# A change to a kernel

A Trainium2 kernel in Tile. Each change is traced through the code before it is run; then its result is given, and at the end why.

## The inputs

The reference program's inputs, by name, type and shape:

~~~text
L0_attn_hidden_states: float32 [1, 2048, 512]
L0_attn_q_w: float32 [512, 512]
L0_attn_q_b: float32 [512]
L0_attn_k_w: float32 [512, 512]
L0_attn_k_b: float32 [512]
L0_attn_v_w: float32 [512, 512]
L0_attn_v_b: float32 [512]
L0_attn_o_w: float32 [512, 512]
L0_attn_o_b: float32 [512]
L0_ffn_sw1: float32 [256, 512]
L0_ffn_swg: float32 [256, 512]
L0_ffn_sw2: float32 [512, 256]
L0_ffn_rw1: float32 [16, 256, 128]
L0_ffn_rwg: float32 [16, 256, 128]
L0_ffn_rw2: float32 [16, 128, 256]
L0_ffn_Wg: float32 [16, 512]
L0_ffn_Wdown: float32 [128, 512]
L0_ffn_Wup: float32 [512, 128]
L0_ffn_biases: float32 [16]
L1_attn_w_qkv: float32 [512, 1536]
L1_attn_w_out: float32 [512, 512]
L1_attn_q_gamma: float32 [32]
L1_attn_k_gamma: float32 [32]
L1_ffn_w_router: float32 [512]
L1_ffn_wq: float32 [512, 2048]
L1_ffn_bq: float32 [2048]
L1_ffn_wk: float32 [512, 1024]
L1_ffn_bk: float32 [1024]
L1_ffn_wv: float32 [512, 1024]
L1_ffn_bv: float32 [1024]
L1_ffn_wo: float32 [2048, 512]
L1_ffn_w_gate: float32 [512, 2048]
L1_ffn_w_up: float32 [512, 2048]
L1_ffn_w_down: float32 [2048, 512]
L1_ffn_ln1_w: float32 [512]
L1_ffn_ln2_w: float32 [512]
~~~

## The kernel

This version passes the check below. Parts that the changes do not touch are left out, as marked.

~~~python
import math
from contextlib import ExitStack
import numpy as np
import concourse.bass as bass
import concourse.tile as tile
from concourse import mybir
from concourse._compat import with_exitstack
from concourse.masks import make_block_diagonal, make_identity
F32 = mybir.dt.float32
BF16 = mybir.dt.bfloat16
AF = mybir.ActivationFunctionType
ALU = mybir.AluOpType
AX = mybir.AxisListType
PSUM = bass.MemoryType.PSUM
P = 128
T = 2048
NT = T // P
D = 512
NC = D // P
HEADS, HD = 16, 32
TB = 512
NTB = T // TB
# ... lines 23 to 25 left out
K2 = T // 8
# ... lines 27 to 31 left out
def two_layer_kernel(ctx: ExitStack, tc: tile.TileContext, a: dict, out: bass.AP):
    nc = tc.nc
    V, S, G, PE = nc.vector, nc.scalar, nc.gpsimd, nc.tensor
    cpool = ctx.enter_context(tc.tile_pool(name="consts", bufs=1))
    keep = ctx.enter_context(tc.tile_pool(name="keep", bufs=1))
    def const(shape, name, pool=cpool, dtype=F32):
        return pool.tile(shape, dtype, tag=name, name=name)
# ... lines 39 to 41 left out
    G.memset(eps5, 1e-5)
    eps_h = const([P, 1], "eps_h")
    G.memset(eps_h, HD * 1e-6)
    eps_d = const([P, 1], "eps_d")
    G.memset(eps_d, D * 1e-6)
    eps6 = const([P, 1], "eps6")
    G.memset(eps6, 1e-6)
    score = const([P, NT], "score", keep)
    mv2 = const([P, NT, 2], "mv2", keep)
    xn_d = tc.dram_tile([T, D], F32, name="xn_d")
    res_d = tc.dram_tile([T, D], F32, name="res_d")
    def load(eng, dst, src):
        eng.dma_start(out=dst, in_=src)
    def layernorm_stats(pool, dst, src, name):
        st = pool.tile([P, 6], F32, tag="bnst", name=name)
        V.bn_stats(out=st, in_=src)
        V.bn_aggr(out=dst, in_=st)
    def rsqrt_into(dst, var, eps, scale=1.0):
        S.activation(dst, var, AF.Sqrt, bias=eps, scale=scale)
        V.reciprocal(dst, dst)
    def normed(b, xr, pool):
        rs = pool.tile([P, 4], F32, tag="rs2", name=f"rs2_{b}")
        rsqrt_into(rs, mv2[:, 4 * b : 4 * b + 4, 1], eps5)
        for i in range(4):
            t = 4 * b + i
            xt, rows = xr[i], slice(t * P, (t + 1) * P)
            xn = pool.tile([P, D], F32, tag="xn2", name=f"xn2_{t}")
            V.tensor_scalar(xn, xt, mv2[:, t, 0:1], rs[:, i : i + 1], ALU.subtract, ALU.mult)
            load(nc.sync, xn_d[rows, :], xn)
            sj = pool.tile([P, D], F32, tag="sj", name=f"sj_{t}", bufs=1)
            V.scalar_tensor_tensor(
                sj, xn, 1.0, wr, ALU.mult, ALU.mult, accum_out=score[:, t : t + 1]
# ... lines 74 to 81 stand in the diff
    def vcopy(o, i):
        V.tensor_copy(o, i)
    def scopy(o, i):
        S.copy(o, i)
    wq_in = ExitStack()
    wq_pool = wq_in.enter_context(tc.tile_pool(name="wqp", bufs=1, side="right"))
    w_qk = const([P, NC, 2 * D], "w_qk", wq_pool)
    w_d = tc.dram_tile([E, T], F32, name="w_d")
    with ExitStack() as l0:
        xp = l0.enter_context(tc.tile_pool(name="xp", bufs=1, side="right"))
        w0 = l0.enter_context(tc.tile_pool(name="w0", bufs=1))
        def weight(name, shape, src, pool=w0):
            t = const(shape, name, pool)
            load(nc.sync, t, src)
# ... lines 96 to 99 left out
        with ExitStack() as p1:
            w1 = p1.enter_context(tc.tile_pool(name="w1", bufs=1))
            wk1 = p1.enter_context(tc.tile_pool(name="wk1", bufs=2))
            ps_kv = p1.enter_context(tc.tile_pool(name="ps_kv", bufs=1, space=PSUM))
            ps1 = p1.enter_context(tc.tile_pool(name="ps1", bufs=2, space=PSUM))
            kc = "(c p) o -> p c o"
            x = {}
            def load_x(t):
                x[t] = wk1.tile([P, D], F32, tag="x", name=f"x_{t}", bufs=8)
                load(nc.sync, x[t], a["x"][t * P : (t + 1) * P, :])
# ... lines 110 to 112 left out
            kb = weight("kb", [P, D], a["k_b"].partition_broadcast(P), w1)
# ... lines 114 to 121 left out
            make_block_diagonal(nc, bmask, HD)
            tie = const([P, E, E], "tie", w1)
            G.memset(tie, 1.0)
            G.affine_select(
                out=tie, in_=tie, pattern=[[1, E], [-1, E]], compare_op=ALU.is_gt, fill=0.0,
                base=0, channel_multiplier=0,
# ... lines 128 to 191 left out
                pk = ps1.tile([P, D], F32, tag="mm", name=f"pk_{t}")
# ... lines 193 to 196 left out
                pv = ps1.tile([P, D], F32, tag="mm", name=f"pv_{t}")
# ... lines 198 to 211 left out
                pg = ps1.tile([P, E], F32, tag="tr", name=f"pg_{t}")
# ... lines 213 to 222 left out
            for g in range(NC):
                V.tensor_tensor(bd[:, g, :], kv[g][:, 0:P], bmask, ALU.mult)
                ks = wk1.tile([P, 1], F32, tag="ks", name=f"ks_{g}")
# ... lines 226 to 234 left out
                wp = ps1.tile([E, TB], F32, tag="tr", name=f"wp_{q}")
# ... lines 236 to 242 left out
        with ExitStack() as p3:
            wk = p3.enter_context(tc.tile_pool(name="wk3", bufs=2, reuse_waits="tile"))
            ps_acc = p3.enter_context(
                tc.tile_pool(name="ps_acc", bufs=1, space=PSUM, reuse_waits="tile")
            )
            ps = p3.enter_context(tc.tile_pool(name="ps3", bufs=7, space=PSUM, reuse_waits="tile"))
            def mm(name):
                return ps.tile([P, TB], F32, tag="mm", name=name)
# ... lines 251 to 255 left out
            class Head:
# ... lines 257 to 284 left out
                def latent(self):
                    b = self.b
                    pl = mm(f"pl_{b}")
# ... lines 288 to 304 left out
                def steps(self):
                    last = self.projected(0)
# ... lines 307 to 309 left out
                    for g in range(1, NC):
# ... lines 311 to 313 left out
                        last = this
# ... lines 315 to 322 left out
            for b in range(NTB):
# ... lines 324 to 329 left out
                acc = ps_acc.tile([P, TB], F32, tag="acc", name=f"acc_{b}")
                for e in range(E):
# ... lines 332 to 336 left out
                    for j in range(2):
                        hb = slice(j * P, (j + 1) * P)
                        pg = mm(f"eg_{b}_{e}_{j}")
                        PE.matmul(pg, rwgT[:, e, hb], xl, start=True, stop=True)
                        pa = mm(f"ea_{b}_{e}_{j}")
                        PE.matmul(pa, rw1T[:, e, hb], xw, start=True, stop=True)
                        h = wk.tile([P, TB], F32, tag="h", name=f"h_{b}_{e}_{j}", bufs=3)
                        glu(pa, pg, h, f"e{b}_{e}_{j}")
                        PE.matmul(
                            acc, rw2T[:, j, e, :], h,
# ... lines 347 to 351 left out
                scopy(accT, acc)
                xr = []
                for i in range(TB // P):
                    t = b * (TB // P) + i
                    xr.append(wk.tile([P, D], F32, tag="xr", name=f"xr_{t}", bufs=4))
                    load(nc.sync, xr[i], res_d[t * P : (t + 1) * P, :])
                for i in range(TB // P):
                    t = b * (TB // P) + i
                    tok = slice(i * P, (i + 1) * P)
                    po = mm(f"po_{b}_{i}")
                    for g in range(NC):
                        PE.matmul(po, atT[:, g, tok], o_wT[:, g, :], start=g == 0, stop=False)
                    for j in range(2):
                        PE.matmul(po, sh[:, j, tok], sw2T[:, j, :], start=False, stop=False)
                    PE.matmul(po, accT[:, tok], WuT, start=False, stop=True)
                    V.tensor_tensor(xr[i], po, xr[i], ALU.add)
                    layernorm_stats(wk, mv2[:, t, :], xr[i], f"st2_{t}")
                normed(b, xr, wk)
    l1 = ctx.enter_context(tc.tile_pool(name="l1", bufs=1, reuse_waits="tile"))
    ident_b = const([P, P], "ident_b", l1, BF16)
    vcopy(ident_b, ident)
    mask = const([P, 3, P], "mask", l1)
    maskT = const([P, 2, P], "maskT", l1)
    mask_b = const([P, 3, P], "mask_b", l1, BF16)
    for m in (mask, maskT):
        G.memset(m, 0.0)
    for m, step, mult in (
        (mask[:, 0, :], 1, -1), (mask[:, 2, :], -1, 1), (maskT[:, 0, :], -1, 1), (maskT[:, 1, :], 1, -1)
    ):
        G.affine_select(
            out=m, in_=m, pattern=[[step, P]], compare_op=ALU.is_ge, fill=NEG, base=0,
            channel_multiplier=mult,
        )
    vcopy(mask_b, mask)
    ones_b = const([P, P], "ones_b", l1, BF16)
    G.memset(ones_b, 1.0)
    ones_f = const([P, HD], "ones_f", l1)
    G.memset(ones_f, 1.0)
    idx = const([P, 2], "idx", l1, mybir.dt.int32)
    gate = const([P, 2], "gate", l1)
# ... lines 392 to 397 stand in the diff
    negT = const([P, NC, T], "negT", qkv, BF16)
    parts = []
    for n in range(2):
# ... lines 401 to 407 stand in the diff
        mx = wk.tile([P, NC, 4, 3], F32, tag="mx", name=f"mx_{i}")
        for g in range(NC):
            lo = 0
            for c in range(nch):
                w = nb // nch + (c < nb % nch)
# ... lines 413 to 440 stand in the diff
        pn = parts[i % 2]
        vcopy(pn[:, :, :, 0], nm)
        V.tensor_tensor(pn[:, :, :, 1], nm, pn[:, :, :, 0], ALU.subtract)
        tn = ps_t.tile([P, NC, P], BF16, tag=ttag, name=f"tn_{i}")
        for g in range(NC):
            PE.transpose(tn[:, g, :], pn[:, g].rearrange("p h d -> p (h d)"), ident_b)
        scopy(negT[:, :, i * P : (i + 1) * P], tn)
    class Steps:
        def __init__(self, tiles, rate, **kw):
            self.tiles, self.kw = list(tiles), kw
            self.steps, self.now, self.rate, self.owed = iter(()), -1, rate, 0.0
            self.busy = False
        def some(self, below=NT):
            self.owed += self.rate
            while self.owed >= 1.0 - 1e-6:
                if not self.one(below):
                    self.owed = 0.0
                else:
                    self.owed -= 1.0
        def one(self, below=NT):
            while self.now < below:
                if next(self.steps, False) is not False:
                    return True
                self.busy = False
                if not self.tiles or self.tiles[0] >= below:
                    return False
                self.now, self.busy = self.tiles.pop(0), True
                self.steps = maxima(self.now, **self.kw)
            return False
        def left(self):
            return self.tiles or self.busy
        def upto(self, below):
            while self.one(below):
                pass
    def rows_of(j):
        return bass.IndirectOffsetOnAxis(ap=idx[:, j : j + 1], axis=0)
    def gather(dst, src, j):
        G.indirect_dma_start(out=dst, out_offset=None, in_=src[:, :], in_offset=rows_of(j))
    tight = dict(space=PSUM, reuse_waits="tile")
    with ExitStack() as p4:
        w4 = p4.enter_context(tc.tile_pool(name="w4", bufs=1, side="right", reuse_waits="tile"))
# ... lines 482 to 490 stand in the diff
            xnq[t] = xq.tile([P, D], F32, tag="xn", name=f"xnq_{t}")
            load(nc.sync, xnq[t], xn_d[t * P : (t + 1) * P, :])
        load_xn(0)
        load(nc.sync, w_v, a["w_qkv"][:, 2 * D : 3 * D].rearrange("(c p) o -> p c o", p=P))
        load_xn(1)
        cosg = const([P, NT, 2, HD], "cosg", w4)
        sing = const([P, NT, 2, HD], "sing", w4)
        gam = const([P, 2, 2, HD], "gam", w4)
        HH = HD // 2
        for tab, src in ((cosg, "cos1"), (sing, "sin1")):
            load(S, tab[:, :, 0, :], a[src])
        for j, n in enumerate(("q_gamma", "k_gamma")):
            load(S, gam[:, 0, j, :], a[n].partition_broadcast(P))
            load(S, gam[:, 1, j, 0:HH], a[n][HH:HD].partition_broadcast(P))
            load(S, gam[:, 1, j, HH:HD], a[n][0:HH].partition_broadcast(P))
        V.tensor_scalar_mul(gam[:, :, 1, :], gam[:, :, 1, :], math.sqrt(HD))
        for h, tab in enumerate((cosg, sing)):
            for j in (1, 0):
                G.tensor_tensor(
                    tab[:, :, j, :], tab[:, :, 0, :],
                    gam[:, h, j].unsqueeze(1).to_broadcast([P, NT, HD]), ALU.mult,
                )
        def turned(t):
            xn = xnq.pop(t)
            if t + 2 < NT:
                load_xn(t + 2)
            xnt = wk.tile([P, NC, P], F32, tag="xnt", name=f"xnt_{t}")
            transpose4(ps_t, lambda c: xn[:, c * P : (c + 1) * P], xnt, f"tr2_{t}", scopy)
            return xnt
        def normed_qk(t, pp):
            qk = wk.tile([P, 2, HEADS, HD], F32, tag="qk", name=f"qk_{t}")
            t1 = wk.tile([P, 2, HEADS, HD], F32, tag="t1", name=f"t1_{t}", bufs=1)
            rr = wk.tile([P, 2, HEADS], F32, tag="rr", name=f"rr_{t}")
            for j in range(2):
                S.activation(t1[:, j].rearrange("p h d -> p (h d)"), pp[j], AF.Square)
            V.tensor_reduce(rr, t1, AX.X, ALU.add)
            rsqrt_into(rr, rr, eps_h)
            for j in range(2):
                V.tensor_tensor(
                    qk[:, j], pp[j].rearrange("p (h d) -> p h d", d=HD),
                    rr[:, j].unsqueeze(2).to_broadcast([P, HEADS, HD]), ALU.mult,
                )
            V.tensor_tensor(
                t1, qk, cosg[:, t].unsqueeze(2).to_broadcast([P, 2, HEADS, HD]), ALU.mult
            )
            t2 = wk.tile([P, 2, HEADS, HD], F32, tag="t2", name=f"t2_{t}", bufs=1)
            for lo, s0 in ((0, HH), (HH, 0)):
                V.tensor_tensor(
                    t2[:, :, :, lo : lo + HH], qk[:, :, :, s0 : s0 + HH],
                    sing[:, t, :, lo : lo + HH].unsqueeze(2).to_broadcast([P, 2, HEADS, HH]),
                    ALU.mult,
# ... lines 542 to 554 stand in the diff
            G.affine_select(
                out=before, in_=before, pattern=[[-1, P]], compare_op=ALU.is_gt, fill=0.0,
                base=0, channel_multiplier=1,
            )
            after = const([P, P], "after", r5)
            G.memset(after, 1.0)
            G.affine_select(
                out=after, in_=after, pattern=[[1, P]], compare_op=ALU.is_gt, fill=0.0,
                base=0, channel_multiplier=-1,
# ... lines 564 to 572 stand in the diff
            vcopy(tokc[:, :, 1], score)
            srow = const([P, T], "srow", r5)
            for q in range(NT // 4):
                tp = ps_t.tile([P, 4 * P], F32, tag="tr", name=f"srow_{q}")
                for i in range(4):
                    t = 4 * q + i
                    PE.transpose(
                        tp[:, i * P : (i + 1) * P], score[:, t : t + 1].to_broadcast([P, P]), ident
                    )
                scopy(srow[:, q * 4 * P : (q + 1) * 4 * P], tp)
                yield
            cnt = const([P, NT, 3], "cnt", r5)
            G.memset(cnt, 0.0)
            for t in range(NT):
                own = score[:, t : t + 1]
                j1 = wk.tile([P, T], F32, tag="j1", name=f"j1_{t}", bufs=1)
                if t > 0:
                    V.tensor_scalar(
                        j1[:, 0 : t * P], srow[:, 0 : t * P], own, None, ALU.is_ge, ALU.add,
                        accum_out=cnt[:, t, 0:1],
                    )
                if t < NT - 1:
                    V.tensor_scalar(
                        j1[:, (t + 1) * P : T], srow[:, (t + 1) * P : T], own, None, ALU.is_gt,
                        ALU.add, accum_out=cnt[:, t, 1:2],
# ... lines 598 to 600 left out
                V.scalar_tensor_tensor(j2, mine, own, before, ALU.is_equal, ALU.mult)
                V.scalar_tensor_tensor(
                    j2, mine, own, j2, ALU.is_gt, ALU.add, accum_out=cnt[:, t, 2:3]
                )
                yield
            sel = const([P, NT], "sel", r5)
            V.tensor_reduce(sel, cnt, AX.X, ALU.add)
            V.tensor_scalar(sel, sel, K2 - 0.5, None, ALU.is_lt)
            inc = const([P, NT], "inc", r5)
            V.tensor_tensor_scan(inc, ones[:, 0:NT], sel, 0.0, ALU.mult, ALU.add)
            V.tensor_tensor(inc, inc, sel, ALU.subtract)
# ... lines 612 to 636 stand in the diff
            for j in range(3):
                pj = ps.tile([P, D], F32, tag="pj", name=f"p{j}_{t}")
                for c in range(NC):
# ... lines 640 to 671 stand in the diff
            return t
        lnw = const([P, 2, NC], "lnw", f5)
        delta = const([P, 2, D], "delta", f5)
        load(S, lnw[:, 0, :], a["ln1_w"])
        load(S, lnw[:, 1, :], a["ln2_w"])
        def rms_norm_T(src, which, name):
            hT = wk.tile([P, NC, K2], F32, tag="hT", name=f"hT_{name}", bufs=1)
            for j in range(2):
                ss = wk.tile([P, 1], F32, tag="ss", name=f"ss_{name}_{j}")
                h = wk.tile([P, D], F32, tag="hn", name=f"hn_{name}_{j}", bufs=1)
# ... lines 682 to 688 stand in the diff
                    hT[:, :, j * P : (j + 1) * P], tp,
                    lnw[:, which].unsqueeze(2).to_broadcast([P, NC, P]), ALU.mult,
                )
            return hT
        def project(hT, wt, j, bias, dst, name):
            pj = ps.tile([P, D], F32, tag="mm", name=name)
            for c in range(NC):
# ... lines 696 to 701 stand in the diff
        k2T = const([P, NKV2, K2], "k2T", f5)
        v2 = const([P, 2, NKV2 * HD2], "v2", f5)
        HH2 = HD2 // 2
        def rope_project(w_in, b_in, ch, dst, name):
            cs = slice(ch * D, (ch + 1) * D)
            wt = stream(w_in[:, cs], f"{name}w_{ch}")
            bt = wk.tile([P, D], F32, tag="bt", name=f"{name}b_{ch}")
            load(nc.sync, bt, b_in[cs].partition_broadcast(P))
            for j in range(2):
                qv = wk.tile([P, NHC, HD2], F32, tag="qv", name=f"{name}v_{ch}_{j}", bufs=1)
                project(hT, wt, j, bt, qv.rearrange("p h d -> p (h d)"), f"{name}p_{ch}_{j}")
                cos = rope2[:, j, 0:HH2].unsqueeze(1)
                sin = rope2[:, j, HH2:P].unsqueeze(1)
                r1 = wk.tile([P, NHC, HD2], F32, tag="r1", name=f"{name}r1_{ch}_{j}", bufs=1)
                r2 = wk.tile([P, NHC, HD2], F32, tag="r2", name=f"{name}r2_{ch}_{j}", bufs=1)
                half = [P, NHC, HH2]
                lo, hi = slice(0, HH2), slice(HH2, HD2)
                for s in (lo, hi):
                    V.tensor_tensor(r1[:, :, s], qv[:, :, s], cos.to_broadcast(half), ALU.mult)
                V.tensor_tensor(r2[:, :, lo], qv[:, :, hi], sin.to_broadcast(half), ALU.mult)
                V.tensor_tensor(r2[:, :, hi], qv[:, :, lo], sin.to_broadcast(half), ALU.mult)
# ... lines 723 to 730 stand in the diff
        for ch in range(NKV2 * HD2 // D):
            cs = slice(ch * D, (ch + 1) * D)
            wt = stream(a["wv"][:, cs], f"v2w_{ch}")
            bt = wk.tile([P, D], F32, tag="bt", name=f"v2b_{ch}")
            load(nc.sync, bt, a["bv"][cs].partition_broadcast(P))
            for j in range(2):
                project(hT, wt, j, bt, v2[:, j, cs], f"v2p_{ch}_{j}")
        oT = f5.tile([P, NH2, K2], F32, tag="big", name="oT")
        def queries(ch):
            q2T = wk.tile([P, NHC, K2], F32, tag="q2T", name=f"q2T_{ch}")
            rope_project(a["wq"], a["bq"], ch, q2T, "q2")
            return q2T
        def attend(ch, q2T):
            rep = NH2 // NKV2
# ... lines 745 to 756 stand in the diff
                    pr[:, :, :n], pS[:, :, :n], 1.0 / math.sqrt(HD2),
                    mask[:, 2 - j : 3, :].rearrange("p b k -> p (b k)").unsqueeze(1)
                    .to_broadcast([P, NHC, n]), ALU.mult, ALU.add,
                )
                V.tensor_reduce(mx[:, 0, :], pr[:, :, :n], AX.X, ALU.max, negate=True)
                for hl in range(NHC):
                    S.activation(
                        pr[:, hl, :n], pr[:, hl, :n], AF.Exp, bias=mx[:, 0, hl : hl + 1],
                        accum_out=mx[:, 1, hl : hl + 1],
                    )
                V.reciprocal(mx[:, 1, :], mx[:, 1, :])
                V.tensor_tensor(
                    pr[:, :, :n], pr[:, :, :n],
                    mx[:, 1, :].unsqueeze(2).to_broadcast([P, NHC, n]), ALU.mult,
                )
                pT = []
# ... lines 773 to 780 stand in the diff
                    kvh = (ch * NHC + h0) // rep
                    for b in range(j + 1):
                        PE.matmul(
                            po[:, h0 : h0 + rep, :].rearrange("p h q -> p (h q)"),
                            v2[:, b, kvh * HD2 : (kvh + 1) * HD2],
# ... lines 786 to 791 stand in the diff
            q2T = queries(ch)
            if waiting is not None:
                attend(*waiting)
            waiting = (ch, q2T)
        attend(*waiting)
        pa = [ps.tile([P, D], F32, tag="mm", name=f"pao_{j}") for j in range(2)]
        for ch in range(NH2 // NC):
            wt = stream(a["wo"][ch * D : (ch + 1) * D, :], f"wo_{ch}")
            for i in range(NC):
                h = ch * NC + i
                for j in range(2):
                    PE.matmul(
# ... lines 804 to 809 stand in the diff
        hT = rms_norm_T(xs, 1, "b")
        NFC = INTER // D
        act = f5.tile([P, INTER // P, K2], F32, tag="big", name="act")
        for ch in range(NFC):
            cs = slice(ch * D, (ch + 1) * D)
            wg = stream(a["w_gate"][:, cs], f"wg_{ch}")
            wu = stream(a["w_up"][:, cs], f"wu_{ch}")
            for i in range(NC):
                fs = slice(i * P, (i + 1) * P)
# ... lines 819 to 827 stand in the diff
        pm = [ps.tile([P, D], F32, tag="mm", name=f"pm_{j}") for j in range(2)]
        for ch in range(NFC):
            wd = stream(a["w_down"][ch * D : (ch + 1) * D, :], f"wd_{ch}")
            for i in range(NC):
                f = ch * NC + i
                for j in range(2):
                    PE.matmul(
# ... lines 835 to 840 stand in the diff
            G.indirect_dma_start(
                out=res_d[:, :], out_offset=rows_of(j), in_=delta[:, j, :], in_offset=None,
                compute_op=ALU.add,
            )
    wo_pool = ctx.enter_context(tc.tile_pool(name="wo_pool", bufs=1, reuse_waits="tile"))
    w_out = const([P, NC, D], "w_out", wo_pool)
    load(S, w_out, a["w_out"].rearrange("(c p) o -> p c o", p=P))
    v = const([P, NT, D], "v", wo_pool)
    for t in range(NT):
        load(nc.sync, v[:, t, :], v_d[t * P : (t + 1) * P, :])
    pt = ctx.enter_context(tc.tile_pool(name="pt", bufs=6, reuse_waits="tile"))
    acc_pool = ctx.enter_context(tc.tile_pool(name="acc_pool", bufs=2, reuse_waits="tile"))
    wk = ctx.enter_context(tc.tile_pool(name="wk7", bufs=2, reuse_waits="tile"))
    ps_s = ctx.enter_context(tc.tile_pool(name="ps_s", bufs=3, **tight))
    ps_v = ctx.enter_context(tc.tile_pool(name="ps_v7", bufs=1, **tight))
    QT = 4
    def units(Q):
        one = [
            (kb, max(QT * Q, kb), min(QT * Q + QT - 1, kb + NWB - 1))
            for kb in range(max(0, QT * Q - NWB + 1), QT * Q + QT)
        ]
        whole = [[u] for u in one if u[2] - u[1] == QT - 1]
        part = [u for u in one if u[2] - u[1] < QT - 1]
        tails = [u for u in part if u[1] == QT * Q]
        heads = {u[1]: u for u in part if u[1] > QT * Q}
# ... lines 866 to 889 stand in the diff
        causal = unit[-1][1] == unit[-1][0]
        spots = []
        if edge and causal and len(unit) == 2:
            spots = [(unit[0][2], 0, 2)]
# ... lines 894 to 913 stand in the diff
        load(nc.sync, res, res_d[rows, :])
        po = ps_s.tile([P, D], F32, tag="s", name=f"po_{i}")
        for g in range(NC):
            PE.matmul(
                po, aT[:, g, j0 : j0 + P], w_out[:, g, :], start=g == 0, stop=g == NC - 1
            )
        o = wk.tile([P, D], F32, tag="o", name=f"o_{i}")
        V.tensor_tensor(o, po, res, ALU.add)
        load(nc.sync, out[rows, :], o)
    class Group:
        def __init__(self, Q, g, aT):
            self.Q, self.g, self.aT, self.us = Q, g, aT, units(Q)
            self.av = self.sm = None
            self.acc = []
        def summed(self, n):
            if (self.Q, self.g) == (NT // QT - 1, NC - 1):
                return n >= len(self.us) - 2
            return n % 3 == 2 and self.Q > 0
        def values(self, n, got):
            Q, g, unit = self.Q, self.g, self.us[n]
            if n == 0:
                self.av = ps_v.tile([P, QT * P], F32, tag="av", name=f"av_{Q}_{g}")
            q0, o = unit[0][1] * P, QT * Q * P
            for kb, t0, t1 in unit:
                for h in range(4):
                    hs = slice((4 * g + h) * HD, (4 * g + h + 1) * HD)
                    PE.matmul(
                        self.av[h * HD : (h + 1) * HD, t0 * P - o : (t1 + 1) * P - o],
                        v[:, kb, hs], got[h // 2][:, h % 2, t0 * P - q0 : (t1 + 1) * P - q0],
                        start=n == 0, stop=n == len(self.us) - 1 and kb == unit[-1][0],
                        skip_group_check=True,
                    )
            if n == len(self.us) - 1:
                scopy(self.aT[:, g, :], self.av)
        def sums(self, got, q0, q1, last):
            first = self.sm is None
            if first:
                self.sm = ps_v.tile([P, QT * P], F32, tag="sm", name=f"sm_{self.Q}_{self.g}")
            for h in range(4):
                PE.matmul(
                    self.sm[h * HD : (h + 1) * HD, q0:q1], ones_f,
                    got[h // 2][:, h % 2, : q1 - q0], start=first, stop=last,
                    skip_group_check=True,
                )
        def gathered(self, n, got):
            unit, o = self.us[n], QT * self.Q * P
            q0, q1 = unit[0][1] * P - o, (unit[-1][2] + 1) * P - o
            if n == 0:
                self.acc = got
# ... lines 963 to 969 stand in the diff
            Q, g, aT = self.Q, self.g, self.aT
            yield
            self.sums(self.acc, 0, QT * P, True)
            rec = wk.tile([P, QT * P], F32, tag="rec", name=f"rec_{Q}_{g}")
            scopy(rec, self.sm)
            for j in range(QT):
                js = slice(j * P, (j + 1) * P)
                V.reciprocal(rec[:, js], rec[:, js])
                V.tensor_tensor(aT[:, g, js], aT[:, g, js], rec[:, js], ALU.mult)
# ... lines 979 to 1001 stand in the diff
                            pass
                        ending = pending[0].ending()
                next(ending, None)
                pending = (group, n, got)
    group.values(*pending[1:])
    group.gathered(*pending[1:])
    for _ in ending:
        pass
    for _ in group.ending():
# ... lines 1011 to 1015 left out
def _layouts(inputs):
    g = {k: np.asarray(w) for k, w in inputs.items()}
    a0, f0, a1, f1 = "L0_attn_", "L0_ffn_", "L1_attn_", "L1_ffn_"
    d = {"x": g[a0 + "hidden_states"].reshape(T, D)}
    for n in "qkvo":
        d[n + "_wT"] = g[f"{a0}{n}_w"].T
        d[n + "_b"] = g[f"{a0}{n}_b"]
    d["q_b"] = d["q_b"].reshape(NC, P).T
    d["sw1T"], d["swgT"], d["sw2T"] = (g[f0 + n].T for n in ("sw1", "swg", "sw2"))
    d["rw1T"], d["rwgT"], d["rw2T"] = (g[f0 + n].transpose(2, 0, 1) for n in ("rw1", "rwg", "rw2"))
    d["WgT"], d["WdT"], d["WuT"] = (g[f0 + n].T for n in ("Wg", "Wdown", "Wup"))
# ... lines 1027 to 1031 left out
    for n in ("ln1_w", "ln2_w"):
        d[n] = g[f1 + n].reshape(NC, P).T
    cos, sin = _rope(T, HD)
    d["cos1"] = np.concatenate([cos, cos], 1)
    d["sin1"] = np.concatenate([-sin, sin], 1)
    d["rope2"] = np.concatenate(_rope(T, HD2), 1)
    for n in ("cos1", "sin1"):
        d[n] = d[n].reshape(NT, P, HD).transpose(1, 0, 2)
    return {k: np.ascontiguousarray(w) for k, w in d.items()}
def kernel(**inputs):
# ... lines 1042 to 1050 left out
    out = nc.dram_tensor("out_0", (T, D), F32, kind="ExternalOutput").ap()
# ... lines 1052 to 1055 left out
~~~

## The check

Each version is built for the chip and then run in the instruction-level simulator with its race detector on. The run must end, and the outputs must be finite and agree with the reference within bounds. A version can fail by a data race, a semaphore race, a deadlock, NaN or inf, wrong values, a read of memory that it has not written, or a refusal by the build. The simulator fills memory that was never written with NaN and refuses most reads of bytes that still belong to an earlier tile. Tile gives a tile its slot at its first write; tiles of one tag take their slots in the order in which the code first writes them, while other ready work may be reordered; a deadlock over slots is found when the kernel is built.

## Change 1, to the kernel above

~~~diff
--- before.py
+++ after.py
@@ -74,8 +74,8 @@
             )
             G.tensor_tensor(xt, xt, xn, ALU.add)
             load(nc.sync, res_d[rows, :], xt)
-    def transpose4(pool, src_of, dst, name, copy):
-        tp = pool.tile([P, NC, P], F32, tag="tr", name=name)
+    def transpose4(pool, src_of, dst, name, copy, tag="tr"):
+        tp = pool.tile([P, NC, P], F32, tag=tag, name=name)
         for c in range(NC):
             PE.transpose(tp[:, c, :], src_of(c), ident)
         copy(dst, tp)
@@ -392,6 +392,7 @@
     xs = const([P, 2, D], "xs", l1)
     rope2 = const([P, 2, P], "rope2", l1)
     v_d = tc.dram_tile([T, D], F32, name="v_d")
+    list_d = tc.dram_tile([K2 + T, 2], F32, name="list_d")
     qkv = ctx.enter_context(tc.tile_pool(name="qkv", bufs=1, reuse_waits="tile"))
     qT = const([P, NC, T], "qT", qkv)
     kT = const([P, NC, T], "kT", qkv)
@@ -401,7 +402,7 @@
         pn = const([P, NC, 4, HD], f"parts{n}", l1, BF16)
         G.memset(pn, 0.0)
         parts.append(pn)
-    def maxima(i, wk, ps_a, tag, ps_t, ttag):
+    def maxima(i, wk, ps_a, ps_t, ttag):
         nb = min(i + 1, NWB)
         kb0 = i + 1 - nb
         nch = -(-nb // 4)
@@ -413,28 +414,23 @@
                 ks = slice((kb0 + lo) * P, (kb0 + lo + w) * P)
                 edge = nb == NWB and c == 0
                 last = c == nch - 1
-                for hp in (1, 0):
-                    pS = ps_a.tile([P, 2, 4 * P], F32, tag=tag, name=f"pa_{i}_{g}_{c}_{hp}")
-                    for hh in range(2):
-                        r = slice((2 * hp + hh) * HD, (2 * hp + hh + 1) * HD)
+                pS = ps_a.tile([P, 4, 4 * P], F32, tag="a", name=f"pa_{i}_{g}_{c}")
+                for h in range(4):
+                    r = slice(h * HD, (h + 1) * HD)
+                    PE.matmul(
+                        pS[:, h, : w * P], qT[r, g, i * P : (i + 1) * P], kT[r, g, ks],
+                        start=True, stop=not (edge or last),
+                    )
+                for h in range(4):
+                    if edge:
+                        PE.matmul(pS[:, h, 0:P], ident_b, mask_b[:, 0, :], start=False, stop=True)
+                    if last:
                         PE.matmul(
-                            pS[:, hh, : w * P], qT[r, g, i * P : (i + 1) * P],
-                            kT[r, g, ks], start=True, stop=not (edge or last),
+                            pS[:, h, (w - 1) * P : w * P], ident_b, mask_b[:, 2, :],
+                            start=False, stop=True,
                         )
-                    for hh in range(2):
-                        if edge:
-                            PE.matmul(
-                                pS[:, hh, 0:P], ident_b, mask_b[:, 0, :], start=False, stop=True
-                            )
-                        if last:
-                            PE.matmul(
-                                pS[:, hh, (w - 1) * P : w * P], ident_b, mask_b[:, 2, :],
-                                start=False, stop=True,
-                            )
-                    V.tensor_reduce(
-                        mx[:, g, 2 * hp : 2 * hp + 2, c], pS[:, :, : w * P], AX.X, ALU.max
-                    )
-                    yield
+                V.tensor_reduce(mx[:, g, :, c], pS[:, :, : w * P], AX.X, ALU.max)
+                yield
                 lo += w
         nm = wk.tile([P, NC, 4], F32, tag="nm", name=f"nm_{i}")
         V.tensor_reduce(nm, mx[:, :, :, :nch], AX.X, ALU.max, negate=True)
@@ -482,9 +478,9 @@
         xq = p4.enter_context(tc.tile_pool(name="xq", bufs=3, side="right", reuse_waits="tile"))
         r5 = p4.enter_context(tc.tile_pool(name="r5", bufs=1, side="right", reuse_waits="tile"))
         wk = p4.enter_context(tc.tile_pool(name="wk4", bufs=2, side="right", reuse_waits="tile"))
-        ps_t = p4.enter_context(tc.tile_pool(name="ps_t4", bufs=2, **tight))
-        ps = p4.enter_context(tc.tile_pool(name="ps4", bufs=4, **tight))
-        ps_r = p4.enter_context(tc.tile_pool(name="ps_r", bufs=1, **tight))
+        ps_a = p4.enter_context(tc.tile_pool(name="ps_a4", bufs=1, **tight))
+        ps = p4.enter_context(tc.tile_pool(name="ps4", bufs=3, **tight))
+        ps_t = p4.enter_context(tc.tile_pool(name="ps_t4", bufs=1, **tight))
         w_v = const([P, NC, D], "w_v", w4)
         xnq = {}
         def load_xn(t):
@@ -542,13 +538,12 @@
                 )
             V.tensor_tensor(qk, t1, t2, ALU.add)
             return qk
-        def turned_qk(t, qk):
-            for j, (dst, cp) in enumerate(((qT, scopy), (kT, vcopy))):
-                transpose4(
-                    ps_t,
-                    lambda g: qk[:, j, 4 * g : 4 * g + 4, :].rearrange("p h d -> p (h d)"),
-                    dst[:, :, t * P : (t + 1) * P], f"trqk_{t}_{j}", cp,
-                )
+        def turned_qk(t, qk, j):
+            dst, cp = ((qT, scopy), (kT, vcopy))[j]
+            transpose4(
+                ps_t, lambda g: qk[:, j, 4 * g : 4 * g + 4, :].rearrange("p h d -> p (h d)"),
+                dst[:, :, t * P : (t + 1) * P], f"trqk_{t}_{j}", cp,
+            )
         def routing():
             before = const([P, P], "before", r5)
             G.memset(before, 1.0)
@@ -564,9 +559,6 @@
             )
             ones = const([P, P], "ones", r5)
             G.memset(ones, 1.0)
-            places = const([P, K2], "places", r5)
-            G.iota(places, pattern=[[1, K2]], base=0, channel_multiplier=0,
-                   allow_small_or_imprecise_dtypes=True)
             tokc = const([P, NT, 2], "tokc", r5)
             G.iota(tokc[:, :, 0], pattern=[[P, NT]], base=0, channel_multiplier=1,
                    allow_small_or_imprecise_dtypes=True)
@@ -612,25 +604,30 @@
             pl = ps_t.tile([P, NT], F32, tag="tr", name="pplace")
             PE.matmul(pl, after, sel, start=True, stop=False)
             PE.matmul(pl, ones, inc, start=False, stop=True)
-            pos = const([P, NT], "pos", r5)
-            V.scalar_tensor_tensor(pos, pl, 1.0, sel, ALU.add, ALU.mult)
-            V.tensor_scalar_add(pos, pos, -1.0)
+            pos = const([P, NT, 3], "pos", r5)
+            V.tensor_scalar_add(pos[:, :, 1], tokc[:, :, 0], float(K2))
+            V.tensor_tensor(pos[:, :, 2], pl, pos[:, :, 1], ALU.subtract)
+            V.tensor_tensor(pos[:, :, 2], pos[:, :, 2], sel, ALU.mult)
+            V.tensor_tensor(pos[:, :, 0], pos[:, :, 2], pos[:, :, 1], ALU.add)
+            place = const([P, NT], "place", r5, mybir.dt.int32)
+            vcopy(place, pos[:, :, 0])
             yield
+            for t in range(NT):
+                G.indirect_dma_start(
+                    out=list_d[:, :],
+                    out_offset=bass.IndirectOffsetOnAxis(ap=place[:, t : t + 1], axis=0),
+                    in_=tokc[:, t, :], in_offset=None,
+                )
+            st = const([P, 2, 2], "st", r5)
+            load(nc.sync, st, list_d[0:K2, :].rearrange("(j p) c -> p j c", p=P))
+            vcopy(idx, st[:, :, 0])
+            S.activation(gate, st[:, :, 1], AF.Sigmoid)
             for j in range(2):
-                pi = ps_t.tile([P, 2], F32, tag="tr", name=f"pi{j}")
-                for t in range(NT):
-                    hot = wk.tile([P, P], F32, tag="hot", name=f"hot_{j}_{t}")
-                    V.tensor_scalar(
-                        hot, places[:, j * P : (j + 1) * P], pos[:, t : t + 1], None, ALU.is_equal
-                    )
-                    PE.matmul(pi, hot, tokc[:, t, :], start=t == 0, stop=t == NT - 1)
-                st = wk.tile([P, 2], F32, tag="st", name=f"gst_{j}")
-                vcopy(st, pi)
-                vcopy(idx[:, j : j + 1], st[:, 0:1])
-                S.activation(gate[:, j : j + 1], st[:, 1:2], AF.Sigmoid)
-                yield
+                gather(xs[:, j, :], xn_d, j)
+                gather(rope2[:, j, :], a["rope2"], j)
+            yield
         route = routing()
-        early = Steps(range(NT // 2 + 1), 2.6, wk=wk, ps_a=ps_r, tag="row", ps_t=ps_t, ttag="tr")
+        early = Steps(range(NT // 2), 1.1, wk=wk, ps_a=ps_a, ps_t=ps_t, ttag="tr")
         xnt, last_qk = turned(0), None
         for t in range(NT):
             pp = []
@@ -640,32 +637,30 @@
                     w = w_v[:, c, :] if j == 2 else w_qk[:, c, j * D : (j + 1) * D]
                     PE.matmul(pj, xnt[:, c, :], w, start=c == 0, stop=c == NC - 1)
                 pp.append(pj)
-                if j == 0 and last_qk is not None:
-                    turned_qk(t - 1, last_qk)
-                early.some(min(t, NT // 2 + 1))
+                if j < 2 and last_qk is not None:
+                    turned_qk(t - 1, last_qk, j)
+                if j == 2 and t < NT - 1:
+                    xnt = turned(t + 1)
+                early.some(min(t if j else t - 1, NT // 2))
             vt = wk.tile([P, D], F32, tag="vt", name=f"vt_{t}")
             scopy(vt, pp[2])
             load(nc.sync, v_d[t * P : (t + 1) * P, :], vt)
-            if t < NT - 1:
-                xnt = turned(t + 1)
             last_qk = normed_qk(t, pp)
             next(route, None)
             next(route, None)
-        turned_qk(NT - 1, last_qk)
-        early.upto(NT // 2 + 1)
+        for j in range(2):
+            turned_qk(NT - 1, last_qk, j)
+        early.upto(NT // 2)
         for _ in route:
             pass
-        for j in range(2):
-            gather(xs[:, j, :], xn_d, j)
-            gather(rope2[:, j, :], a["rope2"], j)
     wq_in.close()
     with ExitStack() as p5:
         f5 = p5.enter_context(tc.tile_pool(name="f5", bufs=1, side="right", reuse_waits="tile"))
         fw = p5.enter_context(tc.tile_pool(name="fw", bufs=5, side="right", reuse_waits="tile"))
         wk = p5.enter_context(tc.tile_pool(name="wk6", bufs=2, side="right", reuse_waits="tile"))
+        ps_a = p5.enter_context(tc.tile_pool(name="ps_a6", bufs=1, **tight))
         ps = p5.enter_context(tc.tile_pool(name="ps6", bufs=4, **tight))
-        ps_s = p5.enter_context(tc.tile_pool(name="ps_s6", bufs=1, **tight))
-        ps_t = p5.enter_context(tc.tile_pool(name="ps_t6", bufs=2, **tight))
+        late = Steps(range(NT // 2, NT), 0.9, wk=wk, ps_a=ps_a, ps_t=ps, ttag="mm")
         def stream(src, name):
             t = fw.tile([P, NC, D], F32, tag="fw", name=name)
             load(nc.sync, t, src.rearrange("(c p) o -> p c o", p=P))
@@ -682,7 +677,7 @@
                 S.activation(h, src[:, j, :], AF.Square, accum_out=ss)
                 rsqrt_into(ss, ss, eps_d)
                 V.tensor_scalar(h, src[:, j, :], ss, math.sqrt(D), ALU.mult, ALU.mult)
-                tp = ps_t.tile([P, NC, P], F32, tag="tr", name=f"trh_{name}_{j}")
+                tp = ps.tile([P, NC, P], F32, tag="mm", name=f"trh_{name}_{j}")
                 for c in range(NC):
                     PE.transpose(tp[:, c, :], h[:, c * P : (c + 1) * P], ident)
                 V.tensor_tensor(
@@ -696,6 +691,8 @@
                 PE.matmul(
                     pj, hT[:, c, j * P : (j + 1) * P], wt[:, c, :], start=c == 0, stop=c == NC - 1
                 )
+                if c % 2:
+                    late.some()
             V.tensor_tensor(dst, pj, bias, ALU.add)
         hT = rms_norm_T(xs, 0, "a")
         NHC = D // HD2
@@ -723,8 +720,8 @@
                 V.tensor_tensor(r1[:, :, lo], r1[:, :, lo], r2[:, :, lo], ALU.subtract)
                 V.tensor_tensor(r1[:, :, hi], r1[:, :, hi], r2[:, :, hi], ALU.add)
                 transpose4(
-                    ps_t, lambda c: r1[:, c, :], dst[:, :, j * P : (j + 1) * P],
-                    f"{name}t_{ch}_{j}", scopy,
+                    ps, lambda c: r1[:, c, :], dst[:, :, j * P : (j + 1) * P],
+                    f"{name}t_{ch}_{j}", scopy, tag="mm",
                 )
         for ch in range(NKV2 // NHC):
             rope_project(a["wk"], a["bk"], ch, k2T[:, ch * NHC : (ch + 1) * NHC, :], "k2")
@@ -745,12 +742,13 @@
             for j in range(2):
                 n = (j + 1) * P
                 nm = f"{ch}_{j}"
-                pS = ps_s.tile([P, NHC, K2], F32, tag="s", name=f"s2_{nm}")
+                pS = ps_a.tile([P, NHC, 4 * P], F32, tag="a", name=f"s2_{nm}")
                 for hl in range(NHC):
                     PE.matmul(
                         pS[:, hl, :n], q2T[:, hl, j * P : (j + 1) * P], k2T[:, (ch * NHC + hl) // rep, 0:n],
                         start=True, stop=True,
                     )
+                late.some()
                 pr = wk.tile([P, NHC, K2], F32, tag="pr", name=f"pr_{nm}")
                 mx = wk.tile([P, 2, NHC], F32, tag="mx2", name=f"mx2_{nm}")
                 V.scalar_tensor_tensor(
@@ -773,8 +771,8 @@
                 for b in range(j + 1):
                     pT.append(wk.tile([P, NHC, P], F32, tag="pT", name=f"pT_{nm}_{b}"))
                     transpose4(
-                        ps_t, lambda c: pr[:, c, b * P : (b + 1) * P], pT[b], f"trp_{nm}_{b}",
-                        scopy,
+                        ps, lambda c: pr[:, c, b * P : (b + 1) * P], pT[b], f"trp_{nm}_{b}",
+                        scopy, tag="mm",
                     )
                 po = ps.tile([P, NHC, P], F32, tag="mm", name=f"o2_{nm}")
                 for h0 in range(0, NHC, rep):
@@ -786,6 +784,7 @@
                             pT[b][:, h0 : h0 + rep, :].rearrange("p h q -> p (h q)"),
                             start=b == 0, stop=b == j,
                         )
+                late.some()
                 vcopy(oT[:, ch * NHC : (ch + 1) * NHC, j * P : (j + 1) * P], po)
         waiting = None
         for ch in range(NH2 // NHC):
@@ -804,6 +803,7 @@
                         pa[j], oT[:, h, j * P : (j + 1) * P], wt[:, i, :],
                         start=h == 0, stop=h == NH2 - 1,
                     )
+                late.some()
         for j in range(2):
             scopy(delta[:, j, :], pa[j])
             V.tensor_tensor(xs[:, j, :], xs[:, j, :], delta[:, j, :], ALU.add)
@@ -819,9 +819,11 @@
                 pg = ps.tile([P, K2], F32, tag="mm", name=f"mg_{ch}_{i}")
                 for c in range(NC):
                     PE.matmul(pg, wg[:, c, fs], hT[:, c, :], start=c == 0, stop=c == NC - 1)
+                late.some()
                 pu = ps.tile([P, K2], F32, tag="mm", name=f"mu_{ch}_{i}")
                 for c in range(NC):
                     PE.matmul(pu, wu[:, c, fs], hT[:, c, :], start=c == 0, stop=c == NC - 1)
+                late.some()
                 sg = wk.tile([P, K2], F32, tag="sg", name=f"sg_{ch}_{i}")
                 S.activation(sg, pg, AF.Silu)
                 V.tensor_tensor(act[:, ch * NC + i, :], pu, sg, ALU.mult)
@@ -835,6 +837,8 @@
                         pm[j], act[:, f, j * P : (j + 1) * P], wd[:, i, :],
                         start=f == 0, stop=f == INTER // P - 1,
                     )
+                late.some()
+        late.upto(NT)
         for j in range(2):
             V.tensor_tensor(delta[:, j, :], pm[j], delta[:, j, :], ALU.add)
             V.tensor_scalar_mul(delta[:, j, :], delta[:, j, :], gate[:, j : j + 1])
@@ -866,24 +870,24 @@
         both = [[u, heads.pop(u[2] + 1)] for u in tails]
         whole.sort(key=lambda u: u[0][0] != QT * Q)
         return whole + both + [[u] for u in heads.values()]
-    def probabilities(g, unit, hp, name, base):
+    def probabilities(g, unit, name, base):
         q0, q1 = unit[0][1] * P, (unit[-1][2] + 1) * P
         n = q1 - q0
-        pS = ps_s.tile([P, 2, QT * P], F32, tag="s", name=f"ps_{name}_{hp}")
-        for hh in range(2):
-            r = slice((2 * hp + hh) * HD, (2 * hp + hh + 1) * HD)
-            for m, (kb, t0, t1) in enumerate(unit):
+        pS = [
+            ps_s.tile([P, 2, QT * P], F32, tag="s", name=f"ps_{name}_{hp}") for hp in range(2)
+        ]
+        for m, (kb, t0, t1) in enumerate(unit):
+            for h in range(4):
+                r = slice(h * HD, (h + 1) * HD)
                 PE.matmul(
-                    pS[:, hh, t0 * P - q0 : (t1 + 1) * P - q0], kT[r, g, kb * P : (kb + 1) * P],
-                    qT[r, g, t0 * P : (t1 + 1) * P], start=m == 0, stop=False,
-                    skip_group_check=True,
-                )
-        late.some()
-        for hh in range(2):
-            h = 2 * hp + hh
+                    pS[h // 2][:, h % 2, t0 * P - q0 : (t1 + 1) * P - q0],
+                    kT[r, g, kb * P : (kb + 1) * P], qT[r, g, t0 * P : (t1 + 1) * P],
+                    start=m == 0, stop=False, skip_group_check=True,
+                )
+        for h in range(4):
             r = slice(h * HD, h * HD + 2)
             PE.matmul(
-                pS[:, hh, :n], ones_b[r, :], negT[r, g, q0:q1], start=False, stop=True,
+                pS[h // 2][:, h % 2, :n], ones_b[r, :], negT[r, g, q0:q1], start=False, stop=True,
                 skip_group_check=True,
             )
         edge = unit[0][2] == unit[0][0] + NWB - 1
@@ -894,20 +898,23 @@
         else:
             spots += [(unit[0][2], 0, 1)] if edge else []
             spots += [(unit[-1][1], 1, 2)] if causal else []
-        for tile_, m0, m1 in spots:
-            s = slice(tile_ * P - q0, tile_ * P - q0 + (m1 - m0) * P)
-            w = (m1 - m0) * P
-            V.tensor_tensor(
-                pS[:, :, s], pS[:, :, s],
-                maskT[:, m0:m1, :].rearrange("p m k -> p (m k)").unsqueeze(1)
-                .to_broadcast([P, 2, w]), ALU.add,
-            )
-        if base:
-            pT = acc_pool.tile([P, 2, QT * P], F32, tag=f"acc{hp}", name=f"acc_{name}_{hp}")
-        else:
-            pT = pt.tile([P, 2, QT * P], F32, tag="pt", name=f"pt_{name}_{hp}")
-        S.activation(pT[:, :, :n], pS[:, :, :n], AF.Exp)
-        return pT
+        got = []
+        for hp in range(2):
+            for tile_, m0, m1 in spots:
+                s = slice(tile_ * P - q0, tile_ * P - q0 + (m1 - m0) * P)
+                w = (m1 - m0) * P
+                V.tensor_tensor(
+                    pS[hp][:, :, s], pS[hp][:, :, s],
+                    maskT[:, m0:m1, :].rearrange("p m k -> p (m k)").unsqueeze(1)
+                    .to_broadcast([P, 2, w]), ALU.add,
+                )
+            if base:
+                pT = acc_pool.tile([P, 2, QT * P], F32, tag=f"acc{hp}", name=f"acc_{name}_{hp}")
+            else:
+                pT = pt.tile([P, 2, QT * P], F32, tag="pt", name=f"pt_{name}_{hp}")
+            S.activation(pT[:, :, :n], pS[hp][:, :, :n], AF.Exp)
+            got.append(pT)
+        return got
     def output(i, aT, j0):
         rows = slice(i * P, (i + 1) * P)
         res = wk.tile([P, D], F32, tag="res", name=f"res_{i}")
@@ -963,7 +970,7 @@
             elif self.summed(n):
                 self.sums(got, q0, q1, False)
             else:
-                for hp, eng in enumerate((G, V if n % 3 == 0 or self.Q == NT // QT - 1 else G)):
+                for hp, eng in enumerate((G, V)):
                     part = self.acc[hp][:, :, q0:q1]
                     eng.tensor_tensor(part, part, got[hp][:, :, : q1 - q0], ALU.add)
         def ending(self):
@@ -979,23 +986,16 @@
                 yield
                 if g == NC - 1:
                     output(QT * Q + j, aT, j * P)
-    late = Steps(
-        range(NT // 2 + 1, NT), 1.0, wk=wk, ps_a=ps_s, tag="s", ps_t=ps_s, ttag="s"
-    )
     pending, ending = None, iter(())
     for Q in range(NT // QT):
-        if Q >= 2:
-            late.upto(QT * Q + QT)
         aT = wk.tile([P, NC, QT * P], F32, tag="aT", name=f"aT_{Q}")
         for g in range(NC):
             group = Group(Q, g, aT)
             for n, unit in enumerate(group.us):
                 name = f"{Q}_{g}_{n}"
-                got = [probabilities(g, unit, 0, name, n == 0)]
+                got = probabilities(g, unit, name, n == 0)
                 if pending is not None:
                     pending[0].values(*pending[1:])
-                got.append(probabilities(g, unit, 1, name, n == 0))
-                if pending is not None:
                     pending[0].gathered(*pending[1:])
                     if pending[1] == len(pending[0].us) - 1:
                         for _ in ending:
~~~

### Trace

1. Hunks in order.
 - `transpose4` gains `tag="tr"`.
 - `list_d` is a new DRAM tile [K2+T, 2] = [2304, 2].
 - `maxima` loses its `tag` parameter. One `pS` [P,4,512] F32 (four banks, tag "a") replaces two two-bank tiles.
 - The p4 PSUM pools become `ps_a4` 1, `ps4` 3, `ps_t4` 1.
 - `turned_qk` handles one `j` per call.
 - `routing` drops `places` and the one-hot matmuls, adds `pos` [P,NT,3], `place` int32, 16 scatters and `st` [P,2,2], and moves the gathers inside.
 - `early` covers tiles 0..7. `turned(t + 1)` moves to j == 2.
 - p5 has `ps_a6` 1 and `ps6` 4; `late` now runs there on tags "a" and "mm".
 - `probabilities` does all four heads. `gathered` uses engines (G, V). The old `late` object and the Q-loop `upto` go.

2. PSUM space. In p4, "a" is 4 x 2048 B = 4 banks, "pj" 3 x 1, and "tr" 1 (the bf16 `tn` is 1 KiB, padded to one bank): 8. In p5, "a" is 4 (`s2` is [P,NHC,512]; `pr[:, c, ...]` and the 128-wide heads give NHC = 4) and "mm" 4: 8. At the end, "s" is 3 x 2 and "av" and "sm" add 2: 8. Each fits the Trainium skill's eight banks (PSUM page) exactly.

3. Names. `early` and `late` both pass wk, ps_a, ps_t and ttag, which match the new signature. `late` is created before `project`, `attend` and the loops that call it. Printed p5 code no longer uses `ps_t` or the old `ps_s`. `probabilities` no longer calls `late`, so nothing there needs the closed p5 pools.

4. `maxima` banks. Row tile h contracts partitions 32h..32h+31 and writes `pS[:, h, : w * P]`, one 2 KiB bank per h. Could two row tiles meet in one bank, which the Trainium skill's PSUM page calls a collision? No: h fixes the bank. The mask matmuls contract all 128 rows, follow on the same queue, and add with start=False onto bits set by that bank's start=True matmul. The reduce writes `mx[:, g, :, c]`, [P,4], from [P,4,w*P]. The shapes agree.

5. Early tiles against qT/kT writes. At trip t, j=0 writes qT of t-1 and j=1 writes kT of t-1.
 - t=0, j=0: below=-1 and now=-1, so the while loop does not enter. At j=1, below=0 and `self.tiles[0] >= below` returns False.
 - t=1, j=0: below=0, nothing starts. At j=1, below=1 and tile 0 starts, both its halves having been written just before.
 - t=5, j=0: below=4 allows tiles up to 3; j=1 allows tile 4.
 - t=15: below is capped at 8, and `early.upto(8)` finishes the rest.
 No read precedes its write in code.

6. p4 slots. At j=2 the matmuls on `xnt` are traced before it is rebound. `xnt` has two buffers. "xn" has three: `load_xn(t+2)` in `turned(t)` needs the slot of t-1, whose transposes came earlier. `pj` needs three tiles per t, and for its slot the next t's p0 waits only for readers in trip t, `normed_qk(t)` or the `vt` copy. Every "tr" tile (`tr2`, `trqk`, `srow`, `pplace`, `tn`) is read out before another is taken, and none spans a yield. One slot therefore suffices.

7. Scatter addresses. `after[p, i]` is 1 for i > p, so `pl` counts selected tokens in lower partitions of the column, plus every earlier column through `ones` and the exclusive `inc`. `pos[:,:,1]` = 256+token; `pos[:,:,2]` = (pl - that)*sel; `pos[:,:,0]` = pl when selected, otherwise 256+token. For token 0 unselected: -256*0+256 = 256. For token 2047 unselected: 2303, the last row. All values are integers under 2^24, exact on VectorE. `pl` is the only PSUM input of its instruction, and the int32 copy loses nothing.

8. Are list rows 0..255 all written? The ranks use `is_ge` against earlier blocks, `is_gt` against later ones and `before` for ties within a block, so they are distinct. Hence `sel` holds exactly 256 tokens, and `pl` covers 0..255 once each. The other rows are unique, as the Trainium skill's DMA page requires of one scatter's indices. Selected tokens leave holes above row 255, but the load takes only `list_d[0:K2, :]`. The holes are never read.

9. Ordering through DRAM. The scatters name `list_d[:, :]`, so each overlaps the next and the load, and Tile's access tracking places the waits. The DMA page says queue order alone does not order two DMAs; completion semaphores do. `tokc[:,:,0]` comes from iota, `tokc[:,:,1]` from `vcopy(..., score)`, and `place` from VectorE, all before the scatters. `st[p, j]` is row 128j+p, matching `idx[:, j]` and `gate[:, j]`. `xs` and `rope2` are gathered after `idx`, and `xn_d` was completed by `normed` in layer 0.

10. `late` with "a" at one slot. In `attend`, `s2` is written, then `late.some()` may trace a `pa` chunk that needs the same slot, before the code reaches the `scalar_tensor_tensor` that frees `s2`. Is this a cycle? That VectorE read depends on the `s2` matmuls and a `pr` slot, whose older users are already traced, and not on the chunk or its reduce. The chunk is not ready without the slot; the read is ready and may go ahead of it. With rate 0.9 a call makes at most one step: possibly the previous tile's tail (`nm`, `tn`), then one new chunk. The tail needs only reduces of chunks ahead of `s2`. The next `s2` waits for the chunk's reduce, which has all it needs. This does not close into a cycle.

11. "mm" at four slots. In `project`, `pj` is held plus at most one `tn`. In the MLP, `pg`, `tn` and `pu` make three. In the wo and down loops, two accumulators plus `tn` make three, and both accumulators get their first matmul before the first `late.some()`. `tn` is emptied by its own `scopy`. A "mm" tile always has a reader independent of later "mm" tiles.

12. negT coverage. Early takes 0..7 and late 8..15; `late.upto(NT)` stands before p5 ends, hence before any `negT[r, g, q0:q1]` read. qT and kT are complete when p4 closes.

13. `probabilities`. Head h writes bank `pS[h // 2][:, h % 2]` only, from row tile h, and `ones_b[r, :]` with r starting at 32h is the same row tile. In a two-part unit, m=0 has start=True and m=1 fills other columns whose bits were cleared; per bank the order is as before. Two "s" tiles of three are held, and both are consumed by `Exp` before a possible `po`. "pt" holds two for the pending unit and two for the current one, of six. An accumulator of group g-1 is summed by its `ending` during group g, before group g+1 needs that slot. `gathered` gives GpSimd only SBUF operands.

14. SBUF. p4 loses `places` and `hot` and gains less. wk6 gains `mx` (192 B) and `nm` (64 B), twice each. The total cannot be formed because constants are left out, and the growth is under about 1 KiB.

15. Weighing. No fault was found. The riskiest new access is the chunk traced in `attend` between the `s2` matmuls and their reader, with one "a" slot; it closes because `V.scalar_tensor_tensor(pr..., pS...)` does not depend on the chunk. Second is the `list_d` scatter, closed by exactly 256 distinct places. The forecast is a pass, with some residue for the slot order and the unseen SBUF total.

Verdict before the run: it passes the check (chance of passing: 80 in 100).

### Result

The version passed the check. It also gave the right result on a Trainium2 chip.

## Why change 1 passed

A near version read memory that it had not written, or went out of bounds:

~~~text
RuntimeError: Attempt to read data for sbuf tensor kT_3449 (id: 670) accessed memory that's potentially conflicting with
  - rwgT_200 (line 38, id: 57)
~~~

From that version to this one:

~~~diff
--- before.py
+++ after.py
@@ -642,5 +642,5 @@
                 if j == 2 and t < NT - 1:
                     xnt = turned(t + 1)
-                early.some(min(t, NT // 2))
+                early.some(min(t if j else t - 1, NT // 2))
             vt = wk.tile([P, D], F32, tag="vt", name=f"vt_{t}")
             scopy(vt, pp[2])
~~~

The tightest place is the split `turned_qk`. In trip t, the j=0 call writes qT for tile t-1, and kT for that tile follows only at j=1. `maxima(i)` reads both: `qT[r, g, i * P : (i + 1) * P], kT[r, g, ks]`, with `ks` ending at tile i.

The gate `early.some(min(t if j else t - 1, NT // 2))` keeps this right. At t=1, j=0 the bound is 0, so `self.tiles[0] >= below` refuses tile 0. At j=1 kT has been written first, the bound is 1, and tile 0 may start.

The near version passes `min(t, NT // 2)`. At t=1, j=0 its bound is already 1. The 1.1 owed buys one step, and tile 0's first chunk reads columns 0 to 127 of kT before `vcopy` has written them. Its message names a read of `kT_3449` over bytes of `rwgT_200`, a layer-0 weight. The message does not name the trip; this first one is likely.

The deciding rule comes from the code and the message: a read traced ahead of its only write has no producer to wait for, so the bytes are still another tile's.

The trace in hindsight. The forecast was right. Step 5 decided it: it ran t=0, 1, 5 and 15 with the `t - 1` bound at j=0 and found both halves written before any chunk could read them, which is the line the near version lacks.

The pass settles step 10's doubt about one "a" slot, step 11's about four "mm" slots, and step 14's SBUF total, which could not be formed. Step 8 leans partly on left-out lines around `mine`. The correct chip run is a result of its own, beside the simulator pass.

To carry over. When a paired write is split across loop trips and a generator that reads both halves is stepped in between, work out the generator's bound at each inner trip, the first one above all, and check that the later half is already written.
